# A change to a kernel

A Trainium2 kernel in raw Bass. Each change is traced through the code before it is run; then its result is given, and at the end why.

## The inputs

From the reference program:

~~~python
kernel_name = 'mk_adj_preln_d2_adj_r2_3fe8db'
~~~

The reference program's inputs, by name, type and shape:

~~~text
x: float32 [4096, 128]
adj: float32 [4096, 4096]
L0_gnn_W_msg: float32 [128, 128]
L0_gnn_b_msg: float32 [128]
L0_gnn_W_ih: float32 [384, 128]
L0_gnn_W_hh: float32 [384, 128]
L0_gnn_b_ih: float32 [384]
L0_gnn_b_hh: float32 [384]
L1_gnn_beta: float32 [1]
~~~

## The kernel

This version passes the check below. Parts that the changes do not touch are left out, as marked.

~~~python
import concourse.bass as bass
from concourse import mybir
from contextlib import ExitStack
def gnn_gru_then_masked_attention(
    nc: bass.Bass,
    x: bass.AP,
    adj: bass.AP,
    W_msg: bass.AP,
    b_msg: bass.AP,
    W_ih: bass.AP,
    W_hh: bass.AP,
    b_ih: bass.AP,
    b_hh: bass.AP,
    beta: bass.AP,
    out: bass.AP,
):
    f32, f16, i32 = mybir.dt.float32, mybir.dt.float16, mybir.dt.int32
    ALU = mybir.AluOpType
    ACT = mybir.ActivationFunctionType
    AX = mybir.AxisListType
    N, D = x.shape
    P = 128
    QD = 32
    G = 16
    NT = N // P
    R = 4
    CH = R * P
    NC = N // CH
    PIECE = 512
    NP = N // PIECE
    KB = PIECE // P
    NK = N // P
    SLOTS = 4
    NPAIR = NK // 2
    NGRP = 4
    NWHOLE, NTURN, NSPLIT = 2, 2, 4
    AHEAD = 3
    NB = 4
    W = 2 * D + 1
    LN_EPS = 1e-5
    NEG = 1e9
    H_SCALE = 2.0 ** 8
    A_SCALE = 2.0 ** 10
    Q_SCALE = 2.0 ** 8
    L_SCALE = Q_SCALE * Q_SCALE
    P_LOG_SCALE = 6.931471805599453
# ... lines 47 to 50 left out
    def tile_cols(ap, j):
        return ap.rearrange("p (i j) -> p j i", j=R)[:, j, :]
    ctx = ExitStack()
    with ctx:
        def sb(name, shape, dt):
            return ctx.enter_context(nc.sbuf_tensor(name, shape, dt))
        def sem(name):
            return ctx.enter_context(nc.semaphore(name))
        ring = sb("adj_ring", [P, SLOTS, R, PIECE], f32)
# ... lines 60 to 91 left out
        m_row = sb("m_row", [P, NT], f32)
        h_st = sb("h_st", [P, R, D], f32)
        hT = sb("hT", [P, CH], f32)
# ... lines 95 to 97 left out
        zT = sb("zT", [P, CH], f32)
        tT = sb("tT", [P, CH], f32)
        nT = sb("nT", [P, CH], f32)
        dT = sb("dT", [P, CH], f32)
# ... lines 102 to 104 left out
        h1n = sb("h1n", [P, R, D], f32)
        neg_mean = sb("neg_mean", [P, NT], f32)
        h_scale = sb("h_scale", [P, R], f32)
        mxo = sb("mxo", [P, NC * G], f32)
        sq = sb("sq", [P, R, D], f32)
        n2 = sb("n2", [P, R], f32)
        va2 = sb("va2", [P, 2 * R], f32)
        rs2 = sb("rs2", [P, 2 * R], f32)
        c1 = sb("c1", [P, 2 * R], f32)
        c2 = sb("c2", [P, 2 * R], f32)
        p_hi = sb("p_hi", [P, NB, CH], f16)
        p_lo = sb("p_lo", [P, NB, CH], f16)
        m_all = sb("m_all", [P, NC, R + G], f32)
        m_now = sb("m_now", [P, R + G], f32)
        idle = sb("idle", [P, 2 * NP + 1], f32)
        sums = sb("sums", [P, R, W], f32)
        o_den = sb("o_den", [P, R], f32)
        o_t, o_st = x1_st, h_st
        masks = h0[:, :, :].rearrange("p (s r q) d -> p s r (q d)", s=2, r=R)
        ring_q = [ring[:, s, :, :].rearrange("p r n -> p (r n)").rearrange("p (g m) -> p g m", g=G)
                  for s in range(SLOTS)]
        turned_mask = turned[:, :, :, :].rearrange("p a b n -> p (a b) n")
        ps = ctx.enter_context(nc.psum_tensor("ps", [P, 8, 512], f32))
        tile2 = [ps[:, 2 * b:2 * b + 2, :].rearrange("p a n -> p (a n)") for b in range(2)]
        AGG, G5, G6, G7 = (ps[:, b, :] for b in (4, 5, 6, 7))
        accs = [ps[:, 4 + r, :] for r in range(R)]
        s_x = [sem(f"x_loaded{g}") for g in range(2)]
# ... lines 132 to 134 left out
        s_ring1 = [sem(f"ring_loaded_again{s}") for s in range(SLOTS)]
# ... lines 136 to 152 left out
        pool_mask = sem("pool_mask")
# ... lines 154 to 159 left out
        s_agg = sem("pair_aggregated")
# ... lines 161 to 171 left out
        s_nT = sem("n_ready")
        s_g = sem("gru_ready")
# ... lines 174 to 185 left out
        s_m = sem("row_max_ready")
        s_ma = sem("mask_taken")
        s_mk = sem("mask_ready")
        s_mq = sem("odd_mask_ready")
        s_tm = sem("mask_tile_turned")
        s_am = sem("mask_added")
        s_s = sem("logits_ready")
# ... lines 193 to 200 left out
        def even(p):
            return p % 4 < 2
        def n_of(p):
            return p // 4 * 2 + p % 2
        ODD = [p for p in range(NPAIR) if not even(p)]
        GATE = 14
        def nth(c, p):
            return NPAIR // 2 * c + n_of(p)
        def tile_of(n):
            return n // 8 * 2 + n % 2, n % 8 // 2, n % 2 == 1
        block = ctx.enter_context(nc.Block())
        @block.sync
        def _(sp):
            def load(c, pc, waits, layer):
                for semaphore, value in waits:
                    sp.wait_ge(semaphore, value)
                slot = pc % SLOTS
                if pc % 2:
                    for a in range(4):
                        sp.dma_start(ring_q[slot][QD * a:QD * (a + 1), :, :],
                                     adj_q[c, pc, a, :, :, :]).then_inc((s_ring1 if layer else s_ring)[slot], 16)
                else:
                    sp.dma_start(ring[:, slot, :, :], adj_v[:, c, :, pc * PIECE:(pc + 1) * PIECE])\
                      .then_inc((s_ring1 if layer else s_ring)[slot], 16)
            def free0(c, pc):
                return [(s_mxd, NP * c + pc + 1)]
            def free1(c, pc):
                i = pc // 2 + 1
                return [(s_tm, NK // 2 * c + KB * i) if pc % 2 else (s_ma, NP // 2 * c + i)]
            def before(c, pc, free):
                return free(c - 1, pc + NP - SLOTS) if pc < SLOTS else free(c, pc - SLOTS)
            for pc in range(NP):
                load(0, pc, before(0, pc, free0) if pc >= SLOTS else [], 0)
            with sp.Fori(1, NC) as c:
                for pc in range(NP):
                    load(c, pc, before(c, pc, free0), 0)
            for pc in range(NP):
                load(0, pc, before(0, pc, free1) if pc >= SLOTS else free0(NC - 1, pc + NP - SLOTS), 1)
            def store(c):
                sp.wait_ge(s_o, c + 1)
                sp.dma_start(out_v[:, c, :, :], o_st[:, :, :]).then_inc(s_out, 16)
            with sp.Fori(1, NC) as c:
                for pc in range(NP):
                    if pc == 6:
                        store(c - 1)
                    load(c, pc, before(c, pc, free1), 1)
            store(NC - 1)
            sp.wait_ge(s_out, 16 * NC)
        @block.gpsimd
        def _(pool):
            seq = [0]
            def link(ins):
                seq[0] += 1
                ins.then_inc(pool_seq, 1)
                pool.wait_ge(pool_seq, seq[0])
            nc.gpsimd.memset(ident[:, :], 0.0).then_inc(s_ident0, 1)
            pool.wait_ge(s_ident0, 1)
            nc.gpsimd.affine_select(out=ident[:, :], in_=ident[:, :], compare_op=ALU.not_equal, fill=1.0,
                                    base=0, pattern=[[-1, P]], channel_multiplier=1).then_inc(s_ident, 1)
            nc.gpsimd.memset(vals[:, :, 2 * D:2 * D + 1], H_SCALE).then_inc(s_ones, 1)
            def lo(c, p):
                n = nth(c, p)
                b = n_of(p) % NSPLIT
                pool.wait_ge(s_hi, n + 1)
                nc.gpsimd.tensor_tensor(split_lo[:, b, :], turned[:, n_of(p) % NTURN, :, :].rearrange("p j n -> p (j n)"),
                                        split_hi[:, b, :], ALU.subtract).then_inc(s_lo, 1)
            def scale_h0(m):
                pool.wait_ge(s_z0, m + 1)
                pool.wait_ge(s_rs0, min(m, 1) + 1)
                s8 = slice(8 * m, 8 * m + 8)
                nc.gpsimd.tensor_tensor(h0[:, s8, :], h0[:, s8, :], rs[:, s8].unsqueeze(2).broadcast_to([P, 8, D]),
                                        ALU.mult).then_inc(s_h0, 1)
            def stage_h(g):
                pool.wait_ge(s_h0, NGRP)
                nc.gpsimd.tensor_copy(h_st[:, :, :], h0[:, bass.ds(g * R, R), :]).then_inc(s_hst, 1)
            def gate(g, base):
                pool.wait_ge(s_nT, g + 1)
                nc.gpsimd.tensor_tensor(dT[:, :], hT[:, :], nT[:, :], ALU.subtract).then_inc(pool_seq, 1)
                pool.wait_ge(pool_seq, base + 1)
                nc.gpsimd.tensor_tensor(dT[:, :], dT[:, :], zT[:, :], ALU.mult).then_inc(pool_seq, 1)
                pool.wait_ge(pool_seq, base + 2)
                nc.gpsimd.tensor_tensor(dT[:, :], dT[:, :], nT[:, :], ALU.add).then_inc(s_g, 1)
            def h1(g):
                pool.wait_ge(s_rs, g + 1)
                nc.gpsimd.tensor_tensor(h1s[:, :, :], z1[:, :, :], h_scale[:, :].unsqueeze(2).broadcast_to([P, R, D]),
                                        ALU.mult).then_inc(s_h1, 1)
            def vals_lo(g):
                pool.wait_ge(s_vh, g + 1)
                nc.gpsimd.tensor_tensor(vals[:, bass.ds(g * R, R), 0:D], h1s[:, :, :],
                                        vals[:, bass.ds(g * R, R), D:2 * D], ALU.subtract).then_inc(s_vl, 1)
            scale_h0(0)
            for p in ODD:
# ... lines 293 to 297 left out
            def chunk0(c, older):
                for p in ODD:
                    if p == GATE:
                        gate(c - 1, 2 * (c - 1))
                    lo(c, p)
                    if older and p == 7:
                        h1(c - 2)
                    if older and p == 11:
                        vals_lo(c - 2)
                stage_h(c)
            chunk0(1, False)
            with pool.Fori(2, NC) as c:
                chunk0(c, True)
            def hold(i):
                nc.gpsimd.tensor_tensor(idle[:, i:i + 1], ident[:, 0:1], ident[:, 0:1], ALU.mult)
            def mask(c, pc):
                slot = pc % SLOTS
                if pc == 0:
                    pool.wait_ge(s_m, c + 1)
                if pc % 2 == 0:
                    buf = pc // 2 % 2
                    pool.wait_ge(s_ring1[slot], 16 * (2 * c + 1 + pc // SLOTS))
                    if pc >= 4 or not (isinstance(c, int) and c == 0):
                        pool.wait_ge(s_s, NK * c + 4 * (pc - 2) - 1)
                    hold(2 * pc)
                    nc.gpsimd.tensor_scalar(masks[:, buf, :, :], ring[:, slot, :, :], -1.0, NEG * L_SCALE,
                                            ALU.add, ALU.mult).then_inc(s_ma, 1)
                    pool.wait_ge(s_ma, NP // 2 * c + pc // 2 + 1)
                    hold(2 * pc + 1)
                    for r in range(R):
                        last = nc.gpsimd.tensor_scalar(masks[:, buf, r, :], masks[:, buf, r, :],
                                                       m_now[:, r:r + 1], None, ALU.subtract)
                    last.then_inc(s_mk, 1)
                else:
                    pool.wait_ge(s_ring1[slot], 64 * (2 * c + 1 + pc // SLOTS))
                    hold(2 * pc)
                    nc.gpsimd.tensor_scalar(ring[:, slot, :, :], ring[:, slot, :, :], -1.0, NEG * L_SCALE,
                                            ALU.add, ALU.mult).then_inc(pool_mask, 1)
                    pool.wait_ge(pool_mask, NP // 2 * c + pc // 2 + 1)
                    nc.gpsimd.tensor_tensor(ring_q[slot], ring_q[slot], m_now[:, R:].unsqueeze(2).broadcast_to([P, G, P]),
                                            ALU.subtract).then_inc(s_mq, 1)
            def output(c, first):
                pool.wait_ge(s_den, c + 1)
                nc.gpsimd.tensor_tensor(o_t[:, :, :], sums[:, :, 0:D], sums[:, :, D:2 * D], ALU.add).then_inc(pool_out, 1)
                pool.wait_ge(pool_out, 2 * c + 1)
                nc.gpsimd.tensor_tensor(o_t[:, :, :], o_t[:, :, :], o_den[:, :].unsqueeze(2).broadcast_to([P, R, D]),
                                        ALU.mult).then_inc(pool_out, 1)
                pool.wait_ge(pool_out, 2 * c + 2)
                if not first:
                    pool.wait_ge(s_out, 16 * c)
                hold(2 * NP)
                nc.gpsimd.tensor_tensor(o_st[:, :, :], o_t[:, :, :], xs[:, bass.ds(c * R, R), :], ALU.add).then_inc(s_o, 1)
            h1(NC - 2)
            vals_lo(NC - 2)
            pool.wait_ge(s_agg, NPAIR * NC)
            mask(0, 0)
            gate(NC - 1, 2 * (NC - 1))
            mask(0, 1)
            h1(NC - 1)
            vals_lo(NC - 1)
            for pc in range(2, NP):
                mask(0, pc)
            def chunk1(c, first):
                for pc in range(NP):
                    if pc == 3:
                        output(c - 1, first)
                    mask(c, pc)
            chunk1(1, True)
            with pool.Fori(2, NC) as c:
                chunk1(c, False)
            output(NC - 1, False)
        @block.scalar
        def _(act):
            for part, (b0, b1) in enumerate(((0, 2), (2, NC))):
                act.dma_start(xs[:, R * b0:R * b1, :].rearrange("p (b j) d -> p b (j d)", j=R),
                              x_v[:, b0:b1, :]).then_inc(s_x[part], 16)
# ... lines 374 to 377 left out
            act.dma_start(b_i[:, :], b_ih.rearrange("(g e) -> e g", g=3),
                          allow_slow_non_contiguous=True).then_inc(s_b, 16)
            act.dma_start(b_h[:, :], b_hh.rearrange("(g e) -> e g", g=3),
                          allow_slow_non_contiguous=True).then_inc(s_b, 16)
            act.dma_start(bt[:, :], beta.partition_broadcast(P)).then_inc(s_b, 16)
            act.wait_ge(s_wps, 1)
# ... lines 384 to 387 left out
            def h_z(m):
                act.wait_ge(s_st, min(m, 1) + 1)
                for t in range(8 * m, 8 * m + 8):
                    last = nc.scalar.activation(h0[:, t, :], xs[:, t, :], ACT.Relu, bias=neg_mean[:, t:t + 1])
                last.then_inc(s_z0, 1)
            def h_hi(m):
                act.wait_ge(s_h0, m + 1)
                nc.scalar.activation(h0_hi[:, 4 * m:4 * m + 4, :], h0[:, 8 * m + 4:8 * m + 8, :], ACT.Copy,
                                     scale=H_SCALE).then_inc(s_h0hi, 1)
            def evacuate(c, p):
                n = nth(c, p)
                if even(p):
                    b = n_of(p) % NWHOLE
                    act.wait_ge(s_t, n + 1)
                    if p >= 4 or not (isinstance(c, int) and c == 0):
                        act.wait_ge(s_agg, NPAIR * c + p - 3)
                    nc.scalar.activation(whole[:, b, :], tile2[p % 2], ACT.Copy,
                                         scale=A_SCALE * H_SCALE).then_inc(s_w32, 1)
                else:
# ... lines 407 to 411 left out
                    if p >= 10 or not (isinstance(c, int) and c == 0):
                        act.wait_ge(s_agg, NPAIR * c + p - 7)
                    nc.scalar.activation(split_hi[:, b, :], pair, ACT.Copy).then_inc(s_hi, 1)
            def take_agg(g):
                act.wait_ge(s_agg, NPAIR * (g + 1))
                nc.scalar.activation(aggT[:, :], AGG, ACT.Copy, scale=1.0 / (H_SCALE * A_SCALE)).then_inc(s_aggT, 1)
            def take_qk(g):
                act.wait_ge(s_qps, g + 1)
                nc.scalar.activation(q_hi[:, bass.ds(g * CH, CH)], G6, ACT.Copy, scale=Q_SCALE)
                nc.scalar.activation(k_hi[:, bass.ds(g * CH, CH)], G6, ACT.Copy,
                                     scale=k_scale[:, :]).then_inc(s_qk, 1)
            def gru(g, p):
                if p == 4:
                    act.wait_ge(s_hTps, g + 1)
                    nc.scalar.activation(hT[:, :], G5, ACT.Copy).then_inc(s_hT, 1)
                    act.wait_ge(s_mps, g + 1)
                    nc.scalar.activation(msgT[:, :], G7, ACT.Relu, bias=b_m[:, :]).then_inc(s_msg, 1)
                if p == 8:
                    act.wait_ge(s_rzps, g + 1)
                    nc.scalar.activation(rT[:, :], G7, ACT.Sigmoid, bias=b_rz[:, 0:1])
                    nc.scalar.activation(zT[:, :], G5, ACT.Sigmoid, bias=b_rz[:, 1:2]).then_inc(s_rz, 1)
                if p == 11:
                    act.wait_ge(s_tT, g + 1)
                    nc.scalar.activation(nT[:, :], tT[:, :], ACT.Tanh, bias=b_i[:, 2:3]).then_inc(s_nT, 1)
            def late(g, p):
                if p == 2:
                    act.wait_ge(s_z1, g + 1)
                    for r in range(R):
                        last = nc.scalar.activation(sq[:, r, :], z1[:, r, :], ACT.Square, accum_out=n2[:, r:r + 1])
                    last.then_inc(s_n2, 1)
                if p == 7:
                    take_qk(g)
                if p == 9:
                    act.wait_ge(s_h1, g + 1)
                    nc.scalar.activation(vals[:, bass.ds(g * R, R), D:2 * D], h1s[:, :, :], ACT.Copy).then_inc(s_vh, 1)
            h_z(0)
            for p in range(NPAIR):
# ... lines 449 to 459 left out
            take_agg(0)
            def chunk0(c, older, final):
                for p in range(2, NPAIR):
                    evacuate(c, p)
                    gru(c - 1, p)
                    if older:
                        late(c - 2, p)
                if not final:
                    evacuate(c + 1, 0)
                    evacuate(c + 1, 1)
                take_agg(c)
            chunk0(1, False, False)
            with act.Fori(2, NC - 1) as c:
                chunk0(c, True, False)
            chunk0(NC - 1, True, True)
            for p in range(2, NPAIR):
                gru(NC - 1, p)
                late(NC - 2, p)
            for p in range(2, NPAIR):
                late(NC - 1, p)
            def probs(c, n):
                U = NK * c + n
                if tile_of(n)[2]:
                    act.wait_ge(s_am, NK // 2 * c + n // 2 + 1)
                else:
                    act.wait_ge(s_s, U + 1)
                if not (isinstance(c, int) and U < NB):
                    act.wait_ge(s_pv, U - NB + 1)
                nc.scalar.activation(p_hi[:, n % NB, :], ps[:, n % NB, :], ACT.Exp,
                                     bias=p_bias[:, :], scale=1.0 / L_SCALE)
                nc.scalar.activation(ps[:, n % NB, :], ps[:, n % NB, :], ACT.Exp,
                                     bias=p_bias[:, :], scale=1.0 / L_SCALE).then_inc(s_p, 1)
            def take_sums(c, first):
                act.wait_ge(s_pv, NK * (c + 1))
                if not first:
                    act.wait_ge(s_o, c)
                for r in (2, 3):
                    nc.scalar.activation(sums[:, r, :], accs[r][:, 0:W], ACT.Copy).then_inc(s_acca, 1)
            def chunk1(c, age):
                for n in range(NK):
                    if age and n == 2:
                        take_sums(c - 1, age == 1)
                    probs(c, n)
            chunk1(0, 0)
            chunk1(1, 1)
            with act.Fori(2, NC) as c:
                chunk1(c, 2)
            take_sums(NC - 1, False)
        @block.vector
        def _(dve):
            seq = [0]
            def link(ins):
                seq[0] += 1
                ins.then_inc(dve_seq, 1)
                dve.wait_ge(dve_seq, seq[0])
            def rsqrt(y, a, t, h, chain):
                chain(nc.vector.tensor_scalar(y.bitcast(i32), a.bitcast(i32), -0.5, float(0x5F3759DF), ALU.mult, ALU.add))
                chain(nc.vector.tensor_scalar(h, a, -0.5, None, ALU.mult))
                for _ in range(3):
                    chain(nc.vector.tensor_tensor(t, y, y, ALU.mult))
                    chain(nc.vector.tensor_tensor(t, t, h, ALU.mult))
                    chain(nc.vector.scalar_tensor_tensor(out=y, in0=t, scalar=1.5, in1=y, op0=ALU.add, op1=ALU.mult))
            def statistics(t0, t1):
                dve.wait_ge(s_x[1] if t0 else s_x[0], 16)
                for t in range(t0, t1):
                    last = nc.vector.bn_stats(stats[:, t, :], xs[:, t, :])
# ... lines 526 to 529 left out
                s8 = slice(t0, t1)
                nc.vector.tensor_scalar(neg_mean[:, s8], mv[:, s8, 0], -1.0, None, ALU.mult).then_inc(s_st, 1)
                link(nc.vector.tensor_scalar(va[:, s8], mv[:, s8, 1], LN_EPS, None, ALU.add))
                rsqrt(rs[:, s8], va[:, s8], nt1[:, s8], nt2[:, s8], link)
                nc.vector.tensor_scalar(rs[:, s8], rs[:, s8], 1.0, None, ALU.mult).then_inc(s_rs0, 1)
            def h_lo(m):
                dve.wait_ge(s_h0hi, m + 1)
                nc.vector.scalar_tensor_tensor(out=h0_lo[:, 4 * m:4 * m + 4, :], in0=h0[:, 8 * m + 4:8 * m + 8, :],
                                               scalar=H_SCALE, in1=h0_hi[:, 4 * m:4 * m + 4, :],
                                               op0=ALU.mult, op1=ALU.subtract).then_inc(s_h0lo, 1)
            def turn(c, p):
                n, pc, j0 = nth(c, p), p // 2, 2 * (p % 2)
                if p % 2 == 0:
                    dve.wait_ge(s_ring[pc % SLOTS], 64 * (2 * c + 1 + pc // SLOTS))
                if p >= 6 or not (isinstance(c, int) and c == 0):
                    dve.wait_ge(s_lo, n - NTURN + 1)
                nc.vector.transpose(turned[:, n_of(p) % NTURN, :, :],
                                    ring_q[pc % SLOTS].rearrange("p g (c j) -> p j g c", c=QD)
                                    [:, j0:j0 + 2, :, :]).then_inc(s_tn, 1)
            def row_max(c, pc):
                if pc % 2 == 0:
                    dve.wait_ge(s_t, nth(c, 2 * pc + 1) + 1)
                    nc.vector.tensor_reduce(mx[:, pc // 2, bass.ds(c, 1), :].rearrange("p a r -> p (a r)"),
                                            ring[:, pc % SLOTS, :, :], AX.X, ALU.max).then_inc(s_mxd, 1)
                else:
                    nc.vector.tensor_reduce(mxq[:, pc // 2, bass.ds(c * G, G)], ring_q[pc % SLOTS], AX.X,
                                            ALU.max).then_inc(s_mxd, 1)
            LINKS, NORM_LINKS = 3, 12
            def gru(g, stage):
                done = [1 if stage == "x1" else 0]
                def link_g(ins):
                    done[0] += 1
                    ins.then_inc(dve_gru, 1)
                    dve.wait_ge(dve_gru, LINKS * g + done[0])
                def link_n(ins):
                    done[0] += 1
                    ins.then_inc(dve_norm, 1)
                    dve.wait_ge(dve_norm, NORM_LINKS * g + done[0])
                if stage == "t":
                    dve.wait_ge(s_nps, g + 1)
                    link_g(nc.vector.scalar_tensor_tensor(out=tT[:, :], in0=G6, scalar=b_h[:, 2:3], in1=rT[:, :],
                                                          op0=ALU.add, op1=ALU.mult))
                    nc.vector.tensor_tensor(tT[:, :], G7, tT[:, :], ALU.add).then_inc(s_tT, 1)
                if stage == "x1":
                    x1 = xs[:, bass.ds(g * R, R), :]
                    dve.wait_ge(s_gps, g + 1)
                    nc.vector.tensor_tensor(x1_st[:, :, :], G5.rearrange("p (r d) -> p r d", r=R), x1,
                                            ALU.add).then_inc(s_x1, 1)
                    dve.wait_ge(s_x1, g + 1)
                    nc.vector.tensor_scalar(xs[:, bass.ds(g * R, 2), :], x1_st[:, 0:2, :], 1.0, None, ALU.mult)
                    for r in range(R):
                        last = nc.vector.bn_stats(stats[:, r, :], x1_st[:, r, :])
                    link_g(last)
                    nc.vector.tensor_scalar(xs[:, bass.ds(g * R + 2, 2), :], x1_st[:, 2:4, :], 1.0, None, ALU.mult)
                    for r in range(R):
                        last = nc.vector.bn_aggr(mv[:, r, :], stats[:, r, :])
                    link_g(last)
                    for r in range(R):
                        last = nc.vector.tensor_scalar(z1[:, r, :], x1_st[:, r, :], mv[:, r, 0:1], 0.0,
                                                       ALU.subtract, ALU.max)
                    last.then_inc(s_z1, 1)
                    nc.vector.tensor_scalar(va2[:, 0:R], mv[:, 0:R, 1], LN_EPS, None, ALU.add)
                if stage == "norm":
                    dve.wait_ge(s_n2, g + 1)
                    link_n(nc.vector.tensor_scalar(va2[:, R:2 * R], n2[:, :], 1e-30, None, ALU.max))
                    rsqrt(rs2[:, :], va2[:, :], c1[:, :], c2[:, :], link_n)
                    nc.vector.tensor_scalar(h_scale[:, :], rs2[:, 0:R], H_SCALE, None, ALU.mult).then_inc(s_rs, 1)
                    for r in range(R):
                        last = nc.vector.tensor_scalar(h1n[:, r, :], z1[:, r, :], rs2[:, R + r:R + r + 1], None,
                                                       ALU.mult)
                    last.then_inc(s_h1n, 1)
                if stage == "qk":
                    dve.wait_ge(s_qk, g + 1)
                    cols = bass.ds(g * CH, CH)
                    nc.vector.scalar_tensor_tensor(out=q_lo[:, cols], in0=G6, scalar=Q_SCALE, in1=q_hi[:, cols],
                                                   op0=ALU.mult, op1=ALU.subtract)
                    nc.vector.scalar_tensor_tensor(out=k_lo[:, cols], in0=G6, scalar=k_scale[:, :], in1=k_hi[:, cols],
                                                   op0=ALU.mult, op1=ALU.subtract).then_inc(s_qkl, 1)
            statistics(0, 8)
            turn(0, 2)
# ... lines 610 to 620 left out
            turn(1, 2)
            dve.wait_ge(s_b, 64)
            nc.vector.tensor_tensor(b_rz[:, :], b_i[:, 0:2], b_h[:, 0:2], ALU.add)
            nc.vector.tensor_scalar(k_scale[:, :], bt[:, :], Q_SCALE, None, ALU.mult)
            link(nc.vector.tensor_scalar(bt_neg[:, :], bt[:, :], -1.0, None, ALU.mult))
            link(nc.vector.tensor_tensor(p_bias[:, :], bt[:, :], bt_neg[:, :], ALU.max))
            nc.vector.tensor_scalar(p_bias[:, :], p_bias[:, :], -1.0, P_LOG_SCALE, ALU.mult, ALU.add).then_inc(s_bias, 1)
            def chunk0(c, older, final):
                row_max(c, 0)
                turn(c, 3)
                row_max(c, 1)
                turn(c, 6)
                if older:
                    gru(c - 2, "norm")
                row_max(c, 2)
                turn(c, 7)
                row_max(c, 3)
                turn(c, 10)
                row_max(c, 4)
                if older:
                    gru(c - 2, "qk")
                turn(c, 11)
                row_max(c, 5)
                gru(c - 1, "t")
                turn(c, 14)
                row_max(c, 6)
                turn(c, 15)
                row_max(c, 7)
                if not final:
                    turn(c + 1, 2)
                gru(c - 1, "x1")
# ... lines 652 to 655 left out
            gru(NC - 2, "norm")
            dve.wait_ge(s_mxd, NP * NC)
            link(nc.vector.tensor_reduce(mxo[:, :], mxq[:, :, :].rearrange("p h t -> p t h"), AX.X, ALU.max))
            mo = mxo[:, :].rearrange("p (c r q) -> p c r q", c=NC, r=R)
            for a in range(4):
                for q in range(4):
                    last = nc.vector.tensor_scalar(mx[QD * q:QD * (q + 1), 4 + a, :, :],
                                                   mo[QD * a:QD * (a + 1), :, :, q], 1.0, None, ALU.mult)
            link(last)
            link(nc.vector.tensor_reduce(m_row[:, :], mx[:, :, :, :].rearrange("p h c r -> p (c r) h"), AX.X, ALU.max))
            link(nc.vector.tensor_scalar(m_row[:, :], m_row[:, :], -1.0, NEG * L_SCALE, ALU.add, ALU.mult))
            mr = m_row[:, :].rearrange("p (c r) -> p c r", c=NC)
            nc.vector.tensor_scalar(m_all[:, :, 0:R], mr, 1.0, None, ALU.mult)
            for a in range(4):
                for q in range(4):
                    last = nc.vector.tensor_scalar(m_all[QD * a:QD * (a + 1), :, R + q::4],
                                                   mr[QD * q:QD * (q + 1), :, :], 1.0, None, ALU.mult)
            link(last)
            nc.vector.tensor_scalar(m_now[:, :], m_all[:, 0, :], 1.0, None, ALU.mult).then_inc(s_m, 1)
            gru(NC - 2, "qk")
            for stage in ("t", "x1", "norm", "qk"):
                gru(NC - 1, stage)
            def turn_mask(c, i):
                slot, j = (i // KB * 2 + 1) % SLOTS, i % KB
                if j == 0:
                    dve.wait_ge(s_mq, NP // 2 * c + i // KB + 1)
                nc.vector.transpose(turned_mask[:, i % 4, :],
                                    ring_q[slot].rearrange("p g (c j) -> p j g c", c=QD)[:, j, :, :]).then_inc(s_tm, 1)
            def add_mask(c, i):
                bank = ps[:, (2 * i + 1) % NB, :]
                dve.wait_ge(s_s, NK * c + 2 * i + 2)
                dve.wait_ge(s_tm, NK // 2 * c + i + 1)
                nc.vector.tensor_tensor(bank, bank, turned_mask[:, i % 4, :], ALU.add).then_inc(s_am, 1)
            def probs_lo(c, n):
                dve.wait_ge(s_p, NK * c + n + 1)
                nc.vector.tensor_tensor(p_lo[:, n % NB, :], ps[:, n % NB, :], p_hi[:, n % NB, :],
                                        ALU.subtract).then_inc(s_pl, 1)
            def take_sums(c, first):
                dve.wait_ge(s_pv, NK * (c + 1))
                if not first:
                    dve.wait_ge(s_o, c)
                for r in (0, 1):
                    nc.vector.tensor_scalar(sums[:, r, :], accs[r][:, 0:W], 1.0, None, ALU.mult).then_inc(s_accd, 1)
            def invert(c):
                dve.wait_ge(s_accd, 2 * (c + 1))
                dve.wait_ge(s_acca, 2 * (c + 1))
                nc.vector.reciprocal(o_den[:, :], sums[:, :, 2 * D]).then_inc(s_den, 1)
            def chunk1(c, age, final):
                for n in range(NK):
                    i = n // 2 + 1
                    if n % 2 and (i < NK // 2 or not final):
                        add_mask(*((c, i) if i < NK // 2 else (c + 1, i - NK // 2)))
                    if n + 1 < NK or not final:
                        probs_lo(*((c, n + 1) if n + 1 < NK else (c + 1, 0)))
                    i += 2
                    if n % 2 and (i < NK // 2 or not final):
                        turn_mask(*((c, i) if i < NK // 2 else (c + 1, i - NK // 2)))
                    if n == 23 and not final:
                        nc.vector.tensor_scalar(m_now[:, :], m_all[:, bass.ds(c + 1, 1), :].rearrange("p a m -> p (a m)"),
                                                1.0, None, ALU.mult).then_inc(s_m, 1)
                    if age and n == 1:
                        invert(c - 1)
                take_sums(c, age == 0)
            for i in range(3):
                turn_mask(0, i)
            add_mask(0, 0)
            probs_lo(0, 0)
            chunk1(0, 0, False)
            with dve.Fori(1, NC - 1) as c:
                chunk1(c, 1, False)
            chunk1(NC - 1, 1, True)
            invert(NC - 1)
        @block.tensor
        def _(pe):
            def block_T(dst, src, first=True):
                return nc.tensor.matmul(dst, lhsT=src, rhs=ident[:, :], start=first, stop=True,
                                        is_transpose=True, skip_group_check=True)
            pe.wait_ge(s_w, 48)
            pe.wait_ge(s_ident, 1)
            for i in range(7):
                last = block_T(ps[:, 6 + i // 4, (i % 4) * P:(i % 4 + 1) * P], w_nat[:, i, :])
            last.then_inc(s_wps, 1)
            def transposes(c, p):
                n, pc = nth(c, p), p // 2
                if p % 2 == 0:
                    pe.wait_ge(s_ring[pc % SLOTS], 16 * (2 * c + 1 + pc // SLOTS))
                if p >= 4 or not (isinstance(c, int) and c == 0):
                    pe.wait_ge(s_w32, n - 1)
                for b in range(2):
                    for r in range(R):
                        last = block_T(tile2[p % 2][:, b * CH + r * P:b * CH + (r + 1) * P],
                                       tile_cols(ring[:, pc % SLOTS, r, :], 2 * (p % 2) + b))
                last.then_inc(s_t, 1)
            def aggregate(c, p):
                n, first_chunk = nth(c, p), isinstance(c, int) and c == 0
                if first_chunk and p % 2 == 0:
                    pe.wait_ge(s_h0 if even(p) else s_h0lo, p // 4 + 1)
                pe.wait_ge(s_w32 if even(p) else s_lo, n + 1)
                if p == 0 and not first_chunk:
                    pe.wait_ge(s_aggT, c)
                for b in range(2):
                    k, cols = 2 * p + b, slice(b * CH, (b + 1) * CH)
# ... lines 758 to 761 left out
                    else:
# ... lines 763 to 766 left out
                        last = nc.tensor.matmul(AGG, lhsT=h0_lo[:, ko, :], rhs=ah, start=False, stop=final)
                last.then_inc(s_agg, 1)
            def gru(g, p, older=True):
                if p == 1:
                    pe.wait_ge(s_hst, g + 1)
                    if older:
                        pe.wait_ge(s_x1, g)
                    for r in range(R):
                        last = block_T(tile_cols(G5, r), h_st[:, r, :])
                    last.then_inc(s_hTps, 1)
                if p == 2:
                    pe.wait_ge(s_aggT, g + 1)
                    nc.tensor.matmul(G7, lhsT=wT[:, 0, :], rhs=aggT[:, :], start=True, stop=True).then_inc(s_mps, 1)
                if p == 5:
                    pe.wait_ge(s_msg, g + 1)
                    for gate, dst in ((0, G7), (1, G5)):
                        nc.tensor.matmul(dst, lhsT=wT[:, 1 + gate, :], rhs=msgT[:, :], start=True, stop=False)
                        last = nc.tensor.matmul(dst, lhsT=wT[:, 4 + gate, :], rhs=hT[:, :], start=False, stop=True)
                    last.then_inc(s_rzps, 1)
                if p == 8:
                    pe.wait_ge(s_rz, g + 1)
                    if older:
                        pe.wait_ge(s_qkl, g)
                    nc.tensor.matmul(G6, lhsT=wT[:, 6, :], rhs=hT[:, :], start=True, stop=True)
                    nc.tensor.matmul(G7, lhsT=wT[:, 3, :], rhs=msgT[:, :], start=True, stop=True).then_inc(s_nps, 1)
                if p == 12:
                    pe.wait_ge(s_g, g + 1)
                    for r in range(R):
                        last = block_T(G5[:, r * P:(r + 1) * P], tile_cols(dT[:, :], r))
                    last.then_inc(s_gps, 1)
            def late(g, p):
                if p == 4:
                    pe.wait_ge(s_h1n, g + 1)
                    for r in range(R):
                        last = block_T(tile_cols(G6, r), h1n[:, r, :])
                    last.then_inc(s_qps, 1)
            def chunk0(c, age, final):
                for p in range(NPAIR):
                    if even((p + 3) % NPAIR) and not (final and p + 3 >= NPAIR):
                        transposes(c if p + 3 < NPAIR else c + 1, (p + 3) % NPAIR)
                    aggregate(c, p)
                    if age >= 1:
                        gru(c - 1, p, older=age >= 2)
                    if age >= 2:
                        late(c - 2, p)
            pe.wait_ge(s_wsb, 2)
            transposes(0, 0)
            transposes(0, 1)
            chunk0(0, 0, False)
            chunk0(1, 1, False)
            with pe.Fori(2, NC - 1) as c:
                chunk0(c, 2, False)
            chunk0(NC - 1, 2, True)
            for p in range(NPAIR):
                gru(NC - 1, p)
                late(NC - 2, p)
            late(NC - 1, 4)
            def logits(c, n):
                pc, j, odd = tile_of(n)
                U = NK * c + n
                if not odd and j == 0:
                    pe.wait_ge(s_mk, NP // 2 * c + pc // 2 + 1)
                if not (isinstance(c, int) and U < NB):
                    pe.wait_ge(s_pl, U - NB + 1)
                bank = ps[:, n % NB, :]
                if not odd:
                    for r in range(R):
                        block_T(bank[:, r * P:(r + 1) * P], tile_cols(masks[:, pc // 2 % 2, r, :], j), first=(r == 0))
                qc = bass.ds(c * CH, CH)
                for kk, qq in ((k_hi, q_hi), (k_hi, q_lo), (k_lo, q_hi)):
                    last = nc.tensor.matmul(bank, lhsT=tile_cols(kk[:, pc * PIECE:(pc + 1) * PIECE], j), rhs=qq[:, qc],
                                            start=(odd and qq is q_hi and kk is k_hi), stop=(kk is k_lo),
                                            skip_group_check=True)
                last.then_inc(s_s, 1)
            def weigh(c, n):
                pc, j, _ = tile_of(n)
                pe.wait_ge(s_pl, NK * c + n + 1)
                for r in range(R):
                    if n == 0 and not (isinstance(c, int) and c == 0):
                        pe.wait_ge(s_accd if r < 2 else s_acca, 2 * c - 1 + r % 2)
                    hi = (tile_cols(p_hi[:, n % NB, :], r), 0)
                    lo = (tile_cols(p_lo[:, n % NB, :], r), D)
# ... lines 849 to 852 left out
                last.then_inc(s_pv, 1)
            def chunk1(c, final):
                for n in range(NK):
                    if n + AHEAD < NK:
                        logits(c, n + AHEAD)
                    elif not final:
                        logits(c + 1, n + AHEAD - NK)
                    weigh(c, n)
            pe.wait_ge(s_qkl, NC)
            pe.wait_ge(s_vl, NC)
            pe.wait_ge(s_ones, 1)
            for n in range(AHEAD):
                logits(0, n)
# ... lines 866 to 869 left out
_INS = ["x", "adj", "L0_gnn_W_msg", "L0_gnn_b_msg", "L0_gnn_W_ih", "L0_gnn_W_hh", "L0_gnn_b_ih", "L0_gnn_b_hh",
        "L1_gnn_beta"]
_OUTS = [((4096, 128), "float32")]
def kernel(**inputs):
# ... lines 874 to 879 left out
    for name in _INS:
        a = _np.ascontiguousarray(inputs[name])
        arrays[f"in_{name}_dram"] = a
        args.append(nc.dram_tensor(f"in_{name}_dram", a.shape, _mybir.dt.from_np(a.dtype), kind="ExternalInput").ap())
    for i, (shape, dtype) in enumerate(_OUTS):
        dt = _mybir.dt.from_np(_np.dtype(dtype))
        args.append(nc.dram_tensor(f"out_{i}_dram", shape, dt, kind="ExternalOutput").ap())
# ... lines 887 to 890 left out
~~~

## The check

Each version is built for the chip and then run in the instruction-level simulator with its race detector on. The run must end, and the outputs must be finite and agree with the reference within bounds. A version can fail by a data race, a semaphore race, a deadlock, NaN or inf, wrong values, a read of memory that it has not written, or a refusal by the build. The simulator fills memory that was never written with NaN and refuses most reads of bytes that still belong to an earlier tile.

## Change 1, to the kernel above

~~~diff
--- before.py
+++ after.py
@@ -114,9 +114,10 @@
         c2 = sb("c2", [P, 2 * R], f32)
         p_hi = sb("p_hi", [P, NB, CH], f16)
         p_lo = sb("p_lo", [P, NB, CH], f16)
-        m_all = sb("m_all", [P, NC, R + G], f32)
-        m_now = sb("m_now", [P, R + G], f32)
-        idle = sb("idle", [P, 2 * NP + 1], f32)
+        m_quad = sb("m_quad", [P, NC, G], f32)
+        m_now = sb("m_now", [P, G], f32)
+        minus_one = sb("minus_one", [P, 1], f32)
+        idle = sb("idle", [P, NP + 1], f32)
         sums = sb("sums", [P, R, W], f32)
         o_den = sb("o_den", [P, R], f32)
         o_t, o_st = x1_st, h_st
@@ -225,8 +226,7 @@
             def free0(c, pc):
                 return [(s_mxd, NP * c + pc + 1)]
             def free1(c, pc):
-                i = pc // 2 + 1
-                return [(s_tm, NK // 2 * c + KB * i) if pc % 2 else (s_ma, NP // 2 * c + i)]
+                return [(s_tm if pc % 2 else s_ma, NK // 2 * c + KB * (pc // 2 + 1))]
             def before(c, pc, free):
                 return free(c - 1, pc + NP - SLOTS) if pc < SLOTS else free(c, pc - SLOTS)
             for pc in range(NP):
@@ -257,6 +257,7 @@
             pool.wait_ge(s_ident0, 1)
             nc.gpsimd.affine_select(out=ident[:, :], in_=ident[:, :], compare_op=ALU.not_equal, fill=1.0,
                                     base=0, pattern=[[-1, P]], channel_multiplier=1).then_inc(s_ident, 1)
+            nc.gpsimd.memset(minus_one[:, :], -1.0)
             nc.gpsimd.memset(vals[:, :, 2 * D:2 * D + 1], H_SCALE).then_inc(s_ones, 1)
             def lo(c, p):
                 n = nth(c, p)
@@ -312,30 +313,15 @@
                 nc.gpsimd.tensor_tensor(idle[:, i:i + 1], ident[:, 0:1], ident[:, 0:1], ALU.mult)
             def mask(c, pc):
                 slot = pc % SLOTS
-                if pc == 0:
+                if pc == 1:
                     pool.wait_ge(s_m, c + 1)
-                if pc % 2 == 0:
-                    buf = pc // 2 % 2
-                    pool.wait_ge(s_ring1[slot], 16 * (2 * c + 1 + pc // SLOTS))
-                    if pc >= 4 or not (isinstance(c, int) and c == 0):
-                        pool.wait_ge(s_s, NK * c + 4 * (pc - 2) - 1)
-                    hold(2 * pc)
-                    nc.gpsimd.tensor_scalar(masks[:, buf, :, :], ring[:, slot, :, :], -1.0, NEG * L_SCALE,
-                                            ALU.add, ALU.mult).then_inc(s_ma, 1)
-                    pool.wait_ge(s_ma, NP // 2 * c + pc // 2 + 1)
-                    hold(2 * pc + 1)
-                    for r in range(R):
-                        last = nc.gpsimd.tensor_scalar(masks[:, buf, r, :], masks[:, buf, r, :],
-                                                       m_now[:, r:r + 1], None, ALU.subtract)
-                    last.then_inc(s_mk, 1)
-                else:
-                    pool.wait_ge(s_ring1[slot], 64 * (2 * c + 1 + pc // SLOTS))
-                    hold(2 * pc)
-                    nc.gpsimd.tensor_scalar(ring[:, slot, :, :], ring[:, slot, :, :], -1.0, NEG * L_SCALE,
-                                            ALU.add, ALU.mult).then_inc(pool_mask, 1)
-                    pool.wait_ge(pool_mask, NP // 2 * c + pc // 2 + 1)
-                    nc.gpsimd.tensor_tensor(ring_q[slot], ring_q[slot], m_now[:, R:].unsqueeze(2).broadcast_to([P, G, P]),
-                                            ALU.subtract).then_inc(s_mq, 1)
+                pool.wait_ge(s_ring1[slot], 64 * (2 * c + 1 + pc // SLOTS))
+                hold(pc)
+                nc.gpsimd.tensor_scalar(ring[:, slot, :, :], ring[:, slot, :, :], -1.0, NEG * L_SCALE,
+                                        ALU.add, ALU.mult).then_inc(pool_mask, 1)
+                pool.wait_ge(pool_mask, NP // 2 * c + pc // 2 + 1)
+                nc.gpsimd.tensor_tensor(ring_q[slot], ring_q[slot], m_now[:, :].unsqueeze(2)
+                                        .broadcast_to([P, G, P]), ALU.subtract).then_inc(s_mq, 1)
             def output(c, first):
                 pool.wait_ge(s_den, c + 1)
                 nc.gpsimd.tensor_tensor(o_t[:, :, :], sums[:, :, 0:D], sums[:, :, D:2 * D], ALU.add).then_inc(pool_out, 1)
@@ -345,20 +331,17 @@
                 pool.wait_ge(pool_out, 2 * c + 2)
                 if not first:
                     pool.wait_ge(s_out, 16 * c)
-                hold(2 * NP)
+                hold(NP)
                 nc.gpsimd.tensor_tensor(o_st[:, :, :], o_t[:, :, :], xs[:, bass.ds(c * R, R), :], ALU.add).then_inc(s_o, 1)
             h1(NC - 2)
             vals_lo(NC - 2)
-            pool.wait_ge(s_agg, NPAIR * NC)
-            mask(0, 0)
-            gate(NC - 1, 2 * (NC - 1))
             mask(0, 1)
             h1(NC - 1)
             vals_lo(NC - 1)
-            for pc in range(2, NP):
+            for pc in (3, 5, 7):
                 mask(0, pc)
             def chunk1(c, first):
-                for pc in range(NP):
+                for pc in (1, 3, 5, 7):
                     if pc == 3:
                         output(c - 1, first)
                     mask(c, pc)
@@ -472,9 +455,18 @@
             with act.Fori(2, NC - 1) as c:
                 chunk0(c, True, False)
             chunk0(NC - 1, True, True)
+            def less_one(c, m, r):
+                pc = 2 * m
+                if r == 0:
+                    act.wait_ge(s_ring1[pc % SLOTS], 16 * (2 * c + 1 + pc // SLOTS))
+                nc.scalar.activation(masks[:, m % 2, r, :], ring[:, pc % SLOTS, r, :], ACT.Identity,
+                                     bias=minus_one[:, :]).then_inc(s_ma, 1)
             for p in range(2, NPAIR):
                 gru(NC - 1, p)
                 late(NC - 2, p)
+                if p in (4, 8):
+                    for r in range(R):
+                        less_one(0, p // 4 - 1, r)
             for p in range(2, NPAIR):
                 late(NC - 1, p)
             def probs(c, n):
@@ -495,15 +487,19 @@
                     act.wait_ge(s_o, c)
                 for r in (2, 3):
                     nc.scalar.activation(sums[:, r, :], accs[r][:, 0:W], ACT.Copy).then_inc(s_acca, 1)
-            def chunk1(c, age):
+            def chunk1(c, age, final):
                 for n in range(NK):
                     if age and n == 2:
                         take_sums(c - 1, age == 1)
                     probs(c, n)
-            chunk1(0, 0)
-            chunk1(1, 1)
-            with act.Fori(2, NC) as c:
-                chunk1(c, 2)
+                    r, m = (n + 1) % 8, (n + 1) // 8 + 1
+                    if r < R and (m < NGRP or not final) and not (n < 7 and age == 0):
+                        less_one(*((c, m) if m < NGRP else (c + 1, m - NGRP)), r)
+            chunk1(0, 0, False)
+            chunk1(1, 1, False)
+            with act.Fori(2, NC - 1) as c:
+                chunk1(c, 2, False)
+            chunk1(NC - 1, 2, True)
             take_sums(NC - 1, False)
         @block.vector
         def _(dve):
@@ -665,16 +661,30 @@
             link(nc.vector.tensor_reduce(m_row[:, :], mx[:, :, :, :].rearrange("p h c r -> p (c r) h"), AX.X, ALU.max))
             link(nc.vector.tensor_scalar(m_row[:, :], m_row[:, :], -1.0, NEG * L_SCALE, ALU.add, ALU.mult))
             mr = m_row[:, :].rearrange("p (c r) -> p c r", c=NC)
-            nc.vector.tensor_scalar(m_all[:, :, 0:R], mr, 1.0, None, ALU.mult)
             for a in range(4):
                 for q in range(4):
-                    last = nc.vector.tensor_scalar(m_all[QD * a:QD * (a + 1), :, R + q::4],
+                    last = nc.vector.tensor_scalar(m_quad[QD * a:QD * (a + 1), :, q::4],
                                                    mr[QD * q:QD * (q + 1), :, :], 1.0, None, ALU.mult)
             link(last)
-            nc.vector.tensor_scalar(m_now[:, :], m_all[:, 0, :], 1.0, None, ALU.mult).then_inc(s_m, 1)
+            nc.vector.tensor_scalar(m_now[:, :], m_quad[:, 0, :], 1.0, None, ALU.mult).then_inc(s_m, 1)
             gru(NC - 2, "qk")
+            def scale_mask(c, m, r):
+                dve.wait_ge(s_ma, NK // 2 * c + KB * m + r + 1)
+                last = nc.vector.tensor_scalar(masks[:, m % 2, r, :], masks[:, m % 2, r, :], NEG * L_SCALE,
+                                               m_row[:, bass.ds(c * R + r, 1)], ALU.mult, ALU.subtract)
+                if r == R - 1:
+                    last.then_inc(s_mk, 1)
             for stage in ("t", "x1", "norm", "qk"):
                 gru(NC - 1, stage)
+                if stage == "t":
+                    for r in range(R):
+                        scale_mask(0, 0, r)
+                    dve.wait_ge(s_nT, NC)
+                    link(nc.vector.tensor_tensor(dT[:, :], hT[:, :], nT[:, :], ALU.subtract))
+                    link(nc.vector.tensor_tensor(dT[:, :], dT[:, :], zT[:, :], ALU.mult))
+                    nc.vector.tensor_tensor(dT[:, :], dT[:, :], nT[:, :], ALU.add).then_inc(s_g, 1)
+                    for r in range(R):
+                        scale_mask(0, 1, r)
             def turn_mask(c, i):
                 slot, j = (i // KB * 2 + 1) % SLOTS, i % KB
                 if j == 0:
@@ -710,8 +720,11 @@
                     i += 2
                     if n % 2 and (i < NK // 2 or not final):
                         turn_mask(*((c, i) if i < NK // 2 else (c + 1, i - NK // 2)))
+                    r, m = n % 8, n // 8 + 1
+                    if r < R and (m < NGRP or not final) and not (m == 1 and age == 0):
+                        scale_mask(*((c, m) if m < NGRP else (c + 1, m - NGRP)), r)
                     if n == 23 and not final:
-                        nc.vector.tensor_scalar(m_now[:, :], m_all[:, bass.ds(c + 1, 1), :].rearrange("p a m -> p (a m)"),
+                        nc.vector.tensor_scalar(m_now[:, :], m_quad[:, bass.ds(c + 1, 1), :].rearrange("p a m -> p (a m)"),
                                                 1.0, None, ALU.mult).then_inc(s_m, 1)
                     if age and n == 1:
                         invert(c - 1)
@@ -825,7 +838,7 @@
                 pc, j, odd = tile_of(n)
                 U = NK * c + n
                 if not odd and j == 0:
-                    pe.wait_ge(s_mk, NP // 2 * c + pc // 2 + 1)
+                    pe.wait_ge(s_mk, NGRP * c + pc // 2 + 1)
                 if not (isinstance(c, int) and U < NB):
                     pe.wait_ge(s_pl, U - NB + 1)
                 bank = ps[:, n % NB, :]
~~~

### Trace

1. The diff, hunk by hunk.
- Buffers: `m_all` becomes `m_quad` [P, NC, G], `m_now` shrinks to [P, G], `minus_one` [P, 1] is new, `idle` shrinks to NP + 1 columns.
- SP: `free1` for even pieces waits on `s_ma` at `NK // 2 * c + KB * (pc // 2 + 1)`.
- Pool: `minus_one` memset; `mask` serves odd pieces only; `hold` indices change; `pool.wait_ge(s_agg, NPAIR * NC)`, even masks and the last `gate` go.
- ACT: `less_one` writes `masks`, increments `s_ma`; `chunk1` gains `final`.
- DVE: `m_quad` fill, `scale_mask`, last gate into `dT` and `s_g`.
- PE: the `s_mk` count is written with NGRP.

2. Constants: N = 4096 gives NC = 8, NP = 8, NK = 32, NPAIR = 16, KB = 4, NGRP = 4. NP // 2 equals NGRP, so the PE wait is unchanged. The buffers shrink overall, and `idle` has 9 columns for indices 1, 3, 5, 7 and 8.

3. `less_one` trips. With `r, m = (n + 1) % 8, (n + 1) // 8 + 1`: n = 7..10 gives m = 2, rows 0..3; n = 15..18 gives m = 3; n = 23..26 gives (c+1, 0); n = 31 gives (c+1, 1) row 0, and n = 0..2 of the next chunk gives rows 1..3. Chunk 0 skips n < 7 because the prelude did m = 0 and 1, and still does n = 31. The final chunk drops m = 4 and 5. Chunks 0, 1, the loop 2..6 and 7 cover all. The order of increments is therefore (c, m, r) lexicographic, 16 per chunk, and `s_ma >= 16c + 4m + r + 1` names exactly that row. `free1(c, 0)` asks 16c + 4, all four rows of piece 0 read.

4. `scale_mask` trips. `r, m = n % 8, n // 8 + 1`: n = 0..3 gives (c, 1), skipped at age 0; 8..11 gives m = 2; 16..19 gives m = 3; 24..27 gives (c+1, 0), skipped at the end. One `s_mk` per group, on row 3; the Trainium skill gives VectorE a strict FIFO, so that increment follows rows 0..2. The count 4c + m + 1 matches `logits`.

5. `masks` aliases `h0`: 2 * 4 * 512 = 32 * 128 elements. Does the lost `s_agg` wait leave h0 readers unordered? On ACT, `chunk0(NC - 1, True, True)` ends with `take_agg(c)`, which waits `s_agg` 128, so PE and the DVE `h_lo` behind `s_h0lo` are done. The Pool reader `stage_h(NC - 1)` remains. Before `less_one(0, 0, r)`, ACT runs `gru(NC - 1, 4)` with `act.wait_ge(s_hTps, g + 1)`, and PE gave that after `pe.wait_ge(s_hst, g + 1)`. Closed.

6. Is a buffer overwritten while PE still transposes it? `less_one(c, 2, 0)` reuses buffer 0, read by logits n = 0, 2, 4, 6. It follows `probs(c, 7)`, which waits `s_am` 16c + 4, from `add_mask(c, 3)`, which waits `s_s` 32c + 8. Logits 7 follows logits 6 on PE, and matmuls complete in order. The same holds at n = 15, 23 and 31. The earlier DVE writes precede the PE reads through `s_mk`.

7. Deadlock around a middle group. PE reaches logits(c, 16) after weigh(c, 12). That weigh needs `s_pl` for n = 12, issued by DVE at n = 11 before `scale_mask(c, 2, 3)`. The scale needs ACT after probs 10. At n = 11 `add_mask(c, 6)` needs logits 13, issued before weigh 10. No cycle. For m = 1, logits 8 comes before weigh 5, and row 3 is scaled at DVE n = 3 from ACT after probs 2. `invert(c - 1)` at DVE n = 1 follows `scale_mask(c, 1, 1)`, which ACT feeds after probs 0; `take_sums` on ACT at n = 2 does not depend on invert.

8. Ring supply. `less_one(c + 1, 0, 0)` after probs 23 needs load(c+1, 0), which needs `s_ma` 16c + 12 (rows at n = 7..10) and, through SP order, load(c, 7) with `s_tm` 16c + 8, given by turn_mask 7 at DVE n = 9. After probs 31, load(c+1, 2) needs 16c + 16 from n = 15..18, and load(c+1, 1) needs turn_mask 11 at n = 17. Load(c, 6), wanted after probs 15, sits behind `store(c - 1)`; Pool runs that output before `mask(c, 3)`, and invert comes at n = 1. Supply stays ahead.

9. The prelude. ACT at p = 4 waits layer-1 load(0, 0), freed by `s_mxd` 61, and at p = 8 load(0, 2); DVE row_max does not depend on these. DVE stage t needs `s_nps`, from PE after `s_rz`, which ACT gives before `less_one(0, 1, ...)`. DVE then waits `s_nT` 8 from ACT p = 11; ACT at p = 9 needs `h1(NC - 2)`, whose `s_rs` came from an earlier norm. Nothing closes a loop.

10. The moved gate. `hT`, `zT`, `nT` are all complete when `s_nT` is 8. Does the DVE write of `dT` race with Pool's gate for NC - 2 or PE's read of it? DVE passed `s_gps` 7 in x1(NC - 2), which follows both. That also orders the eighth `s_g` increment behind Pool's seventh and PE's wait on it. The RAW steps use `link`.

11. `m_now`: DVE rewrites it at n = 23. At n = 19 turn_mask 12 waited `s_mq` 4c + 4, so Pool's mask(c, 7) has read it. Pool rereads after `s_m` at pc == 1, the first call. `m_quad[..., q::4]` has [32, 8, 4], as does `mr`.

12. `minus_one` carries no increment of its own. Later Pool instructions increment `s_h0` and `s_hst`, and ACT is behind both; each Q7 core takes its work FIFO and completion needs all eight, so the memset has landed. Closed by `act.wait_ge(s_h0, m + 1)` in `h_hi`.

13. Values. `(adj - 1) * NEG * L_SCALE - m_row[c*R + r]` equals the old expression with `m_all[:, c, r]`. `m_row` is finished by a `link`. Identity with a [P, 1] bias is an ordinary ACTIVATE, and tensor_scalar may mix an immediate with a pointer scalar.

14. One operand is new in kind: `m_row[:, bass.ds(c * R + r, 1)]`, a pointer scalar at a register-held offset. The other printed pointer scalars are static. The Trainium skill does not say that such an offset is refused; a build refusal remains the residual risk.

15. Weighing: no fault found in counts, order or values. The riskiest new access is the ACT write over the h0/masks buffer, closed first by `take_agg` plus `s_hTps`, and later by `s_am` behind `s_s`. A pass is expected, with the dynamic scalar operand the main doubt.

Verdict before the run: it passes the check (chance of passing: 77 in 100).

### Result

The version passed the check.

## Why change 1 passed

A near version deadlocked:

~~~text
DeadlockException: Deadlock detected!
simulate(): machine quiescent with 56 timeline(s) still parked — deadlock:
  core 0 I-1151: parked on SemWait { wait: SyncWait { sync_type: semaphore, id: 152, ant_name: Some("z1_ready"), wait_mode: sem_ge_imm, wait_value: Some(8), wait_reg: None }, receive_overhead_ns: 8 }
  core 0 I-230: parked on SemWait { wait: SyncWait { sync_type: semaphore, id: 166, ant_name: Some("mask_tile_turned"), wait_mode: sem_ge_imm, wait_value: Some(4), wait_reg: None }, receive_overhead_ns: 0 }
[cut]
~~~

From that version to this one:

~~~diff
--- before.py
+++ after.py
@@ -678,7 +678,12 @@
                 gru(NC - 1, stage)
                 if stage == "t":
-                    for m in range(2):
-                        for r in range(R):
-                            scale_mask(0, m, r)
+                    for r in range(R):
+                        scale_mask(0, 0, r)
+                    dve.wait_ge(s_nT, NC)
+                    link(nc.vector.tensor_tensor(dT[:, :], hT[:, :], nT[:, :], ALU.subtract))
+                    link(nc.vector.tensor_tensor(dT[:, :], dT[:, :], zT[:, :], ALU.mult))
+                    nc.vector.tensor_tensor(dT[:, :], dT[:, :], nT[:, :], ALU.add).then_inc(s_g, 1)
+                    for r in range(R):
+                        scale_mask(0, 1, r)
             def turn_mask(c, i):
                 slot, j = (i // KB * 2 + 1) % SLOTS, i % KB
~~~

The easiest place to break is the last GRU gate. Change 1 removes `gate(NC - 1, 2 * (NC - 1))` from Pool, whose remaining calls `gate(c - 1, 2 * (c - 1))` for c = 1 to 7 raise `s_g` only to 7. PE at p == 12 runs `pe.wait_ge(s_g, g + 1)` with g = 7 and needs 8. The new DVE line `nc.vector.tensor_tensor(dT[:, :], dT[:, :], nT[:, :], ALU.add).then_inc(s_g, 1)` supplies the eighth, after `dve.wait_ge(s_nT, NC)`.

The near version differs only in that stage "t": both mask groups are scaled and no gate follows, so `s_g` stops at 7. PE never gives `s_gps` 8, and DVE stage "x1" stops before `s_z1` 8. The message shows the wait on "z1_ready" for 8, which is `late(NC - 1, 2)` on ACT. `turn_mask` lies behind "x1" on DVE, so "mask_tile_turned" never reaches 4, likely the wait of `load(0, 5, ...)` on SP.

The deciding rule comes from the code: a removed increment must be issued elsewhere if a wait still counts it. In the kernel before the change, the Pool call supplied it. Splitting the two scale groups around the gate was not what removed the deadlock: ACT feeds both before p = 11. Gate after both groups: not run.

The trace in hindsight. The forecast was right. Step 10 decided it: it takes the DVE increment as the eighth `s_g`, behind Pool's seventh, and orders the `dT` writes by `s_gps` 7. It did not spell out that Pool alone stops at 7. Step 9 then finds no loop in the prelude.



Step 12 leans on `h_hi`, whose calls are left out; the printed `s_hst` to `s_hTps` chain reaches ACT's first `less_one` anyway. Step 5 assumes that the left-out parts of `aggregate` and the uncalled-in-print `h_lo` end before `s_agg` 128.

The result settles step 14's doubt for build and simulator: the scalar `m_row[:, bass.ds(c * R + r, 1)]` is accepted. Its chip behaviour was not run.

To carry over. When a block that increments a semaphore moves to another engine, count the increments left on the old engine against the highest wait value, and find the line that supplies the rest and the order of its buffer accesses.
